# A change to a kernel

A Trainium2 kernel in raw Bass. Each change is traced through the code before it is run; then its result is given, and at the end why.

## The kernel

This version passes the check below. Parts that the changes do not touch are left out, as marked.

~~~python
from contextlib import ExitStack
import concourse.bass as bass
from concourse import mybir
F32 = mybir.dt.float32
F32R = mybir.dt.float32r
BF16 = mybir.dt.bfloat16
I32 = mybir.dt.int32
U32 = mybir.dt.uint32
ALU = mybir.AluOpType
ACT = mybir.ActivationFunctionType
AX = mybir.AxisListType
P = 128
TOPK = 2
LORA_SCALING = 2.0
ROUTED_SCALE = 2.5
def adaln_moe(nc, x, cond, w_base, b_base, lora_a, lora_b, gate_w, w_gate, w_up, w_down,
              sw_gate, sw_up, sw_down, out):
    NB, SEQ, D = x.shape
    E, RANK, _ = lora_a.shape
    F = w_gate.shape[2]
    T = NB * SEQ
    NT = T // P
    K = D // P
    ER = E * RANK
    NS = sw_gate.shape[1] // F
    NE = E + NS
    FULL = F // P
    REST = F - FULL * P
    FC = FULL + 1
    NBLK = (TOPK * T + E * (P - 1)) // P
# ... lines 31 to 41 stand in the diff
    x1_dram = nc.dram_tensor("x1_rows", (T, D), F32, kind="Internal").ap()
    y_dram = nc.dram_tensor("y_slots", (NBLK * P, D), F32, kind="Internal").ap()
    base_dram = nc.dram_tensor("base_rows", (NPRE * P, D), F32, kind="Internal").ap()
    with ExitStack() as ctx:
        def sb(name, shape, dt=F32, where=ctx):
            return where.enter_context(nc.sbuf_tensor(name, shape, dt))
        def sem(name):
# ... lines 49 to 59 stand in the diff
        top_w = [sb(f"top_w{c}", [P, NT]) for c in range(TOPK)]
# ... lines 61 to 66 stand in the diff
            b_h = sb("b_h", [P, DX], F32R, proj)
# ... lines 68 to 74 stand in the diff
            with ExitStack() as raw:
                base_raw = sb("base_raw", [P, K, D], F32, raw)
                a_raw = sb("a_raw", [P, D], F32, raw)
                b_raw = sb("b_raw", [P, K, ER], F32, raw)
                g_raw = sb("g_raw", [E, D], F32, raw)
                gate_t = sb("gate_t", [P, K, E], F32, raw)
# ... lines 81 to 93 stand in the diff
            res = [sb(f"res{i}", [P, D], F32, ffn) for i in range(2)]
            with ExitStack() as route:
                R3 = [P, NT, E]
                with ExitStack() as math:
                    prob = sb("prob", R3, F32, math)
                    prob2 = sb("prob2", R3, F32, math)
# ... lines 100 to 116 stand in the diff
                bbase = sb("bbase", [P, E], F32, route)
                slot_f = sb("slot_f", [P, TOPK, NT], F32, route)
# ... lines 119 to 141 stand in the diff
        s_tx, s_txh, s_txl = sem("s_tx"), sem("s_txh"), sem("s_txl")
        s_main, s_hw, s_thw = sem("s_main"), sem("s_hw"), sem("s_thw")
        s_hwh, s_hwl = sem("s_hwh"), sem("s_hwl")
        s_p, s_x1, s_lg = sem("s_p"), sem("s_x1"), sem("s_lg")
        s_x1st = [sem(f"s_x1st{i}") for i in range(2)]
        s_r, s_exp, s_exp_in, s_gz = sem("s_r"), sem("s_exp"), sem("s_exp_in"), sem("s_gz")
        s_mark, s_rank = sem("s_mark"), sem("s_rank")
        s_hot = sem("s_hot")
        s_perm, s_routed = sem("s_perm"), sem("s_routed")
        def ffn_sems(tag):
            names = "row rt rth rtl G U act g gT gTh gTl D y".split()
            return {n: [sem(f"{tag}_{n}{i}") for i in range(2)] if n == "row" else sem(f"{tag}_{n}")
                    for n in names}
        fp, fe, fs = ffn_sems("pre"), ffn_sems("ex"), ffn_sems("post")
        s_yst = [sem(f"s_yst{i}") for i in range(2)]
        s_idx = sem("s_idx")
        s_bres = [sem(f"s_bres{i}") for i in range(2)]
        s_bout = [sem(f"s_bout{i}") for i in range(2)]
        s_res = [sem(f"s_res{i}") for i in range(2)]
# ... lines 161 to 167 stand in the diff
        def known(i, below):
            return isinstance(i, int) and i < below
# ... lines 170 to 173 left out
        def turns(eng, lo, hi, step, n=2, after=None):
            count = (hi - lo) // n
            if count:
                with eng.Fori(0, count) as j:
                    for u in range(n):
                        step(j * n + (lo + u), (lo + u) % n)
                        if after:
                            after(j, u)
            for i in range(lo + n * count, hi):
# ... lines 183 to 206 stand in the diff
            for c in range(TOPK):
                v.tensor_scalar(row_hot[c][buf][:], iota_row[:], row_of[:, c, bass.ds(t, 1)], None, ALU.is_equal)
# ... lines 209 to 212 left out
        def _(sp):
            sp.dma_start(g_raw[:], gate_w).then_inc(s_cw, 16)
            sp.dma_start(base_raw[:], w_base.rearrange("(k p) c -> p k c", p=P)).then_inc(s_cw, 16)
            sp.dma_start(a_raw[:], lora_a.rearrange("e r c -> (e r) c")).then_inc(s_cw, 16)
# ... lines 217 to 219 left out
            sp.dma_start(bias[:, 0:D], b_base.rearrange("(a o) -> a o", a=1).broadcast_to([P, D])).then_inc(s_cw, 16)
            for k in range(K):
                sp.dma_start(b_col[:, k:k + 1], b_base[k * P:(k + 1) * P].rearrange("(p a) -> p a", a=1)
                             ).then_inc(s_cw, 16)
            for h in range(2):
# ... lines 225 to 272 stand in the diff
                sp.dma_start(rows[par][:], x1_dram[bass.ds(t * P, P), :]).then_inc(s["row"][par], 16)
            def load_res(t, par, done):
                sp.dma_start(res[par][:], x_rows[bass.ds(t * P, P), :]).then_inc(done[par], 16)
# ... lines 276 to 283 stand in the diff
                store_base(t - 2, par)
                load_res(t, par, s_bres)
            turns(sp, 2, NPRE, step_p)
            store_base(NPRE - 2, NPRE % 2)
            store_base(NPRE - 1, (NPRE - 1) % 2)
            def store_y(i, par):
# ... lines 290 to 304 stand in the diff
                load_res(t, t % 2, s_res)
# ... lines 306 to 325 stand in the diff
            def link(ins):
                n_pool[0] += 1
                ins.then_inc(s_pool, 1)
                pool.wait_ge(s_pool, n_pool[0])
            def before_dma():
                pool.tensor_tensor(spare[0:1, 1:2], spare[0:1, 0:1], spare[0:1, 0:1], ALU.add)
            link(pool.memset(spare[:], 0.0))
# ... lines 333 to 349 stand in the diff
            pool.iota(step128[:], pattern=[[P, NT]], base=0, channel_multiplier=0, **small)
            pool.iota(iota_row[:], pattern=[[1, P]], base=0, channel_multiplier=0, **small)
# ... lines 352 to 356 left out
                                    pattern=[[1, P]], channel_multiplier=-1))
            link(pool.memset(upto[:], 1.0))
# ... lines 359 to 364 stand in the diff
                if not known(i, 2):
                    pool.wait_ge(fe["rt"], i - 1)
                pool.tensor_copy(idx[par][:], perm_i[:, bass.ds(i, 1)]).then_inc(s_idx, 1)
# ... lines 368 to 375 left out
            pool.wait_ge(s_yst[0], 16 * ((NBLK + 1) // 2))
            pool.wait_ge(s_yst[1], 16 * (NBLK // 2))
            def gather_y(t, count, to, to_idx, counted, landed):
                for c in range(TOPK):
                    pool.tensor_copy(to_idx[c][:], slot_i[:, c, bass.ds(t, 1)]).then_inc(counted, 1)
                    pool.wait_ge(counted, count + (c + 1))
                    before_dma()
                    pool.indirect_dma_start(to[c][:], None, y_dram,
                                            bass.IndirectOffsetOnAxis(ap=to_idx[c][:, 0:1], axis=0)
                                            ).then_inc(landed, 16)
            def gather_late(t, par):
                if not known(t, NPRE + 2):
# ... lines 388 to 401 stand in the diff
        def pe_turn_g(pe, s, i):
            pe.wait_ge(s["g"], i + 1)
            for c in range(FC):
                mm = pe.transpose(TB[:, c * P:(c + 1) * P], g[:, c * P:(c + 1) * P], ident[:])
            mm.then_inc(s["gT"], 1)
        def pe_gate_up(pe, s, e, rows_ready):
            pe.wait_ge(s["rth"], rows_ready)
            pe.wait_ge(s["rtl"], rows_ready)
            for b, c, name in ((GB, 0, "G"), (UB, F, "U")):
                for k in range(K):
                    wh = gu_h[:, bass.ds(e, 1), k, c:c + F].rearrange("p e f -> p (e f)")
                    wl = gu_l[:, bass.ds(e, 1), k, c:c + F].rearrange("p e f -> p (e f)")
                    mm = three_pass(pe, b[:, 0:F], rt_h[:, k * P:(k + 1) * P], rt_l[:, k * P:(k + 1) * P],
                                    wh, wl, k == 0, k == K - 1)
                mm.then_inc(s[name], 1)
        def pe_turn_rows(pe, s, i, par):
            pe.wait_ge(s["row"][par], half_of(i, par) * 16 + 16)
            for k in range(K):
                mm = pe.transpose(XB[:, k * P:(k + 1) * P], rows[par][:, k * P:(k + 1) * P], ident[:])
            mm.then_inc(s["rt"], 1)
# ... lines 422 to 451 left out
        def dve_rows(v, s, i):
            v.wait_ge(s["rth"], i + 1)
            v.tensor_tensor(rt_l[:], XB[:, 0:D], rt_h[:].bitcast(F32), ALU.subtract).then_inc(s["rtl"], 1)
        def pe_shared(pe, s, u, par, last=False, early=None, late=None):
# ... lines 456 to 474 left out
        def act_shared(sc, s, u, last=False):
            if not known(u, 1):
                act_gt(sc, s, u * 2 - 1)
            act_silu(sc, s, u * 2)
            act_gt(sc, s, u * 2)
            act_silu(sc, s, u * 2 + 1)
            if not last:
                act_rows(sc, s, u + 1)
        @block.tensor
        def _(pe):
# ... lines 485 to 501 left out
            for o in range(K):
                mm = pe.matmul(bank[4][:, 0:E], b_col[:, o:o + 1].broadcast_to([P, P]), gate_t[:, o, :],
# ... lines 504 to 512 stand in the diff
                    pe.wait_ge(s_txh, i + 1)
                    pe.wait_ge(s_txl, i + 1)
                    if not known(i, 4):
                        pe.wait_ge(s_lg, i - 3)
                mm = three_pass(pe, MAIN[par][:, 0:DX + ER], xt_h[par % 2][:, k * P:(k + 1) * P],
                                xt_l[par % 2][:, k * P:(k + 1) * P], wa_h[:, k, :], wa_l[:, k, :],
                                k == 0, k == K - 1)
                if k == K - 1:
                    mm.then_inc(s_main, 1)
            def turn_hw(i):
                pe.wait_ge(s_hw, i + 1)
                pe.transpose(THW[:, 0:P], hw[:], ident[:]).then_inc(s_thw, 1)
# ... lines 525 to 529 left out
            def step(i, par):
                main(i, par, 0)
# ... lines 532 to 538 stand in the diff
            pe.wait_ge(s_cwh, 1)
            pe.wait_ge(s_cwl, 1)
            turn_x(0, 0)
            for i in range(4):
                step(i, i)
# ... lines 544 to 549 stand in the diff
                pe.wait_ge(s_mark, 1)
                W = (NT + 1) * E
                pe.matmul(RANK_B[:, 0:W], tri[:], mark[:].rearrange("p t e -> p (t e)"), start=True, stop=True)
                for t in range(NT):
                    src = mark[:, t:t + 1, :].broadcast_to([P, NT - t, E])
                    mm = pe.matmul(RANK_B[:, (t + 1) * E:W], ones[:], src, start=False, stop=(t == NT - 1),
                                   skip_group_check=True)
                mm.then_inc(s_rank, 1)
            def perm(t, buf):
                pe.wait_ge(s_hot, t + 1)
                for c in range(TOPK):
                    mm = pe.matmul(PERM_B[:, 0:NBLKP], row_hot[c][buf][:], blk_hot[c][buf][:],
                                   start=isinstance(t, int) and t == 0 and c == 0,
                                   stop=isinstance(t, int) and t == NT - 1 and c == TOPK - 1)
                mm.then_inc(s_perm, 1)
            def perm_a(u):
                perm((u - HOT0) * 4, 0)
                perm((u - HOT0) * 4 + 1, 1)
            def perm_b(u):
# ... lines 569 to 585 stand in the diff
            def expert_of(i):
                return pe.value_load(blk_e[0:1, bass.ds(i, 1)], min_val=NS, max_val=NE - 1)
# ... lines 588 to 591 left out
            def e_step(i, par, e_prev, e):
                pe_turn_g(pe, fe, i - 1)
                pe_gate_up(pe, fe, e, i + 1)
                if not (isinstance(i, int) and i == NBLK - 1):
                    pe_turn_rows(pe, fe, i + 1, 1 - par)
                e_down(i - 1, e_prev)
            e0, e1 = expert_of(0), expert_of(1)
            pe.wait_ge(fp["y"], NPRE)
            pe_turn_rows(pe, fe, 0, 0)
# ... lines 601 to 611 stand in the diff
            e_down(NBLK - 1, eb)
            n = NT - NPRE
            pe.wait_ge(fe["y"], NBLK)
# ... lines 615 to 617 left out
            pe_shared(pe, fs, n - 1, (n - 1) % 2, last=True)
# ... lines 619 to 624 stand in the diff
            sc.copy(gate_t[:].rearrange("p k e -> p (k e)"), bank[3][:, 0:K * E]).then_inc(s_gate, 1)
# ... lines 626 to 629 left out
            sc.copy(b_h[:], bank[2][:, 0:DX]).then_inc(s_cwh, 1)
            def a_x(i, par):
                sc.wait_ge(s_tx, i + 1)
                if not known(i, 2):
                    sc.wait_ge(s_main, i - 1)
                sc.copy(xt_h[par % 2][:], TX[:, 0:D]).then_inc(s_txh, 1)
# ... lines 636 to 671 stand in the diff
                sc.wait_ge(s_bout[p], 16 * (NPRE // 2))
            def e_y(i, par):
                sc.wait_ge(fe["D"], i + 1)
                if not known(i, 2):
                    sc.wait_ge(s_yst[par], half_of(i, par) * 16)
                sc.copy(y_sb[par][:], YB[:, 0:D]).then_inc(fe["y"], 1)
            def e_step(i, par):
                act_gt(sc, fe, i - 1)
                act_silu(sc, fe, i)
                if not (isinstance(i, int) and i == NBLK - 1):
                    act_rows(sc, fe, i + 1)
                e_y(i - 1, 1 - par)
# ... lines 684 to 699 left out
        def _(v):
# ... lines 701 to 703 left out
            v.tensor_tensor(b_l[:], bank[2][:, 0:DX], b_h[:].bitcast(F32), ALU.subtract).then_inc(s_cwl, 1)
            def v_x(i, par):
                v.wait_ge(s_txh, i + 1)
                v.tensor_tensor(xt_l[par % 2][:], TX[:, 0:D], xt_h[par % 2][:].bitcast(F32),
                                ALU.subtract).then_inc(s_txl, 1)
            def v_hw(i, par):
                v.wait_ge(s_main, i + 1)
                w = w_tok[:, bass.ds(i, 1), :].rearrange("p t (e r) -> p (t e) r", r=1).broadcast_to([P, E, RANK])
                v.scalar_tensor_tensor(out=hw[:].rearrange("p (e r) -> p e r", e=E),
                                       in0=MAIN[par][:, DX:DX + ER].rearrange("p (e r) -> p e r", e=E),
                                       scalar=LORA_SCALING, in1=w, op0=ALU.mult, op1=ALU.mult).then_inc(s_hw, 1)
            def v_hwl(i):
                v.wait_ge(s_hwh, i + 1)
# ... lines 717 to 725 stand in the diff
                if not known(i, 1):
                    v_hwl(i - 1)
                if not (isinstance(i, int) and i + 1 >= NT):
                    v_x(i + 1, par + 1)
                v_hw(i, par)
                if not known(i, 1):
                    v_x1(i - 1, (par - 1) % 4)
            v_x(0, 0)
            for i in range(4):
                step(i, i)
# ... lines 736 to 741 stand in the diff
                count[0] += 1
                ins.then_inc(s_r, 1)
                v.wait_ge(s_r, count[0])
            def over_e(a):
# ... lines 746 to 751 stand in the diff
                yield "exp"
# ... lines 753 to 797 left out
                yield link(v.tensor_tensor(blk_cmp[:],
                                           iota_blk[0:1, :].rearrange("p (b o) -> p b o", o=1)
                                           .broadcast_to([1, NBLKP, E]),
# ... lines 801 to 808 stand in the diff
                    if next(todo, None) == "exp":
                        break
            def final(s, u, par, counted):
                v.wait_ge(s["D"], u * 2 + 2)
                if not known(u, 2):
                    v.wait_ge(counted[par], half_of(u, par) * 16)
                v.tensor_tensor(y_sb[par][:], YB[:, 0:D], res[par][:], ALU.add).then_inc(s["y"], 1)
            def shared(s, u, par, counted, last=False, mid=None, end=None):
                if not known(u, 1):
                    dve_gt(v, s, u * 2 - 1)
                dve_g(v, s, u * 2)
                if not known(u, 1):
                    final(s, u - 1, 1 - par, counted)
                if mid:
                    mid()
                dve_gt(v, s, u * 2)
                dve_g(v, s, u * 2 + 1)
                if not last:
                    dve_rows(v, s, u + 1)
                if end:
                    end()
            def base_tile(u, par, last=False, mid=None, end=None):
                shared(fp, u, par, s_bout, last, mid, end)
# ... lines 832 to 855 stand in the diff
                dve_g(v, fe, i)
                if not (isinstance(i, int) and i == NBLK - 1):
                    dve_rows(v, fe, i + 1)
# ... lines 859 to 865 left out
            def add_picks(to, picks, t, counted, n):
                for c in range(TOPK):
                    v.scalar_tensor_tensor(out=to[:], in0=picks[c][:], scalar=top_w[c][:, bass.ds(t, 1)],
# ... lines 869 to 894 stand in the diff
def kernel(**inputs):
# ... lines 896 to 909 left out
~~~

## The check

Each version is built for the chip and then run in the instruction-level simulator with its race detector on. The run must end, and the outputs must be finite and agree with the reference within bounds. A version can fail by a data race, a semaphore race, a deadlock, NaN or inf, wrong values, a read of memory that it has not written, or a refusal by the build. The simulator fills memory that was never written with NaN and refuses most reads of bytes that still belong to an earlier tile.

## Change 1, to the kernel above

~~~diff
--- before.py
+++ after.py
@@ -31,11 +31,12 @@
     NBLKP = NBLK + NBLK % 2
     DX = D + E
     HOT0 = 4
-    NPRE = HOT0 + NT // 4
+    HOT1 = HOT0 + NT // 4
+    NPRE = HOT1 + 2
     FIN_A = 3 * NPRE - NT + 2
     RANK_AT = 2
     MATH = 6
-    assert NPRE % 2 == 0 and FIN_A % 2 == 0 and FIN_A >= 2 and NPRE > FIN_A
+    assert HOT1 % 2 == 0 and NPRE % 2 == 0 and FIN_A % 2 == 0 and FIN_A >= 2 and NPRE > FIN_A
     assert SEQ * 2 == P and K == 2 and ER == P and NS == 2 and E == 8 and REST > 0
     x_rows = x.rearrange("b s d -> (b s) d")
     out_rows = out.rearrange("b s d -> (b s) d")
@@ -49,11 +50,12 @@
             return ctx.enter_context(nc.semaphore(name))
         bank = [ctx.enter_context(nc.psum_tensor(f"bank{i}", [P, 512], F32)) for i in range(8)]
         gu_h = sb("gu_h", [P, NE, K, 2 * F], F32R)
+        dn_h = sb("dn_h", [P, NE, FC, D], F32R)
+        with ExitStack() as own:
+            gu_own = sb("gu_own", [P, NE, K, 2 * F], F32, own)
+            dn_own = sb("dn_own", [P, NE, FC, D], F32, own)
         gu_l = sb("gu_l", [P, NE, K, 2 * F], F32R)
-        dn_h = sb("dn_h", [P, NE, FC, D], F32R)
         dn_l = sb("dn_l", [P, NE, FC, D], F32R)
-        gu_raw = sb("gu_raw", [P, K, 2 * F])
-        dn_raw = sb("dn_raw", [P, FC, D])
         ident = sb("ident", [P, P])
         spare = sb("spare", [1, 4])
         logits = sb("logits", [P, NT, E])
@@ -61,6 +63,21 @@
         slot_i = sb("slot_i", [P, TOPK, NT], I32)
         perm_i = sb("perm_i", [P, NBLKP], I32)
         blk_e = sb("blk_e", [1, NBLKP], I32)
+        blk_pack = sb("blk_pack", [1, NBLKP], I32)
+        rows = [sb(f"rows{i}", [P, D]) for i in range(2)]
+        rt_h = sb("rt_h", [P, D], F32R)
+        rt_l = sb("rt_l", [P, D], F32R)
+        act = sb("act", [P, F])
+        g = sb("g", [P, FC * P])
+        down_e = sb("down_e", [P, E])
+        tri = sb("tri", [P, P], BF16)
+        ones = sb("ones", [P, P], BF16)
+        step128 = sb("step128", [P, NT])
+        upto = sb("upto", [P, E, E])
+        iota_row = sb("iota_row", [P, P])
+        iota_blk = sb("iota_blk", [P, NBLKP])
+        tok_id = sb("tok_id", [P, NT])
+        mark = sb("mark", [P, NT + 1, E], BF16)
         with ExitStack() as proj:
             wa_h = sb("wa_h", [P, K, DX + ER], F32R, proj)
             wa_l = sb("wa_l", [P, K, DX + ER], F32R, proj)
@@ -68,7 +85,7 @@
             b_l = sb("b_l", [P, DX], F32R, proj)
             bias = sb("bias", [P, DX], F32, proj)
             w_tok = sb("w_tok", [P, NT, E], F32, proj)
-            xin = [sb(f"xin{i}", [P, D], F32, proj) for i in range(2)]
+            xin = [sb(f"xin{i}", [P, 2, D], F32, proj) for i in range(2)]
             hw = sb("hw", [P, ER], F32, proj)
             hw_h = sb("hw_h", [P, P], F32R, proj)
             hw_l = sb("hw_l", [P, P], F32R, proj)
@@ -81,13 +98,8 @@
                 b_col = sb("b_col", [P, K], F32, raw)
             xt_h = [sb(f"xt_h{i}", [P, D], F32R, proj) for i in range(2)]
             xt_l = [sb(f"xt_l{i}", [P, D], F32R, proj) for i in range(2)]
-            x1 = [sb(f"x1_{i}", [P, D], F32, proj) for i in range(2)]
+            x1 = [sb(f"x1_{i}", [P, 2, D], F32, proj) for i in range(2)]
         with ExitStack() as ffn:
-            rows = [sb(f"rows{i}", [P, D], F32, ffn) for i in range(2)]
-            rt_h = sb("rt_h", [P, D], F32R, ffn)
-            rt_l = sb("rt_l", [P, D], F32R, ffn)
-            act = sb("act", [P, F], F32, ffn)
-            g = sb("g", [P, FC * P], F32, ffn)
             gt_h = sb("gt_h", [P, FC * P], F32R, ffn)
             gt_l = sb("gt_l", [P, FC * P], F32R, ffn)
             y_sb = [sb(f"y_sb{i}", [P, D], F32, ffn) for i in range(2)]
@@ -100,17 +112,11 @@
                     pos = sb("pos", R3, F32, math)
                     tmp = sb("tmp", R3, BF16, math)
                     hot = [sb(f"hot{c}", R3, BF16, math) for c in range(TOPK)]
-                    mark = sb("mark", [P, NT + 1, E], BF16, math)
                     over = sb("over", [P, E, NT], BF16, math)
                 row_hot = [[sb(f"row_hot{c}_{i}", [P, P], F32R, route) for i in range(4)] for c in range(TOPK)]
                 blk_hot = [[sb(f"blk_hot{c}_{i}", [P, NBLKP], F32R, route) for i in range(4)] for c in range(TOPK)]
                 red = sb("red", [P, NT], F32, route)
                 top_v = [sb(f"top_v{c}", [P, NT], F32, route) for c in range(TOPK)]
-                down_e = sb("down_e", [P, E], F32, route)
-                tri = sb("tri", [P, P], BF16, route)
-                ones = sb("ones", [P, P], BF16, route)
-                step128 = sb("step128", [P, NT], F32, route)
-                upto = sb("upto", [P, E, E], F32, route)
                 ee = sb("ee", [P, E, E], F32, route)
                 nb = sb("nb", [P, E], F32, route)
                 bend = sb("bend", [P, E], F32, route)
@@ -119,23 +125,21 @@
                 part_i = sb("part_i", [P, TOPK, NT], I32, route)
                 blk_of = sb("blk_of", [P, TOPK, NT], F32, route)
                 row_of = sb("row_of", [P, TOPK, NT], F32, route)
-                iota_row = sb("iota_row", [P, P], F32, route)
-                iota_blk = sb("iota_blk", [P, NBLKP], F32, route)
-                tok_id = sb("tok_id", [P, NT], F32, route)
                 blk_cmp = sb("blk_cmp", [1, NBLKP, E], BF16, route)
                 blk_ef = sb("blk_ef", [1, NBLKP], F32, route)
+                pack_f = sb("pack_f", [1, NBLKP], F32, route)
             idx = [sb(f"idx{i}", [P, 1], I32, ffn) for i in range(2)]
             pick = [[sb(f"pick{c}_{i}", [P, D], F32, ffn) for i in range(2)] for c in range(TOPK)]
             pidx = [[sb(f"pidx{c}_{i}", [P, 1], I32, ffn) for i in range(2)] for c in range(TOPK)]
-            e_res = sb("e_res", [P, D], F32, ffn)
-            e_pick = [sb(f"e_pick{c}", [P, D], F32, ffn) for c in range(TOPK)]
-            e_pidx = [sb(f"e_pidx{c}", [P, 1], I32, ffn) for c in range(TOPK)]
+            e_res = [sb(f"e_res{i}", [P, D], F32, ffn) for i in range(2)]
+            e_pick = [[sb(f"e_pick{c}_{i}", [P, D], F32, ffn) for i in range(2)] for c in range(TOPK)]
+            e_pidx = [[sb(f"e_pidx{c}_{i}", [P, 1], I32, ffn) for i in range(2)] for c in range(TOPK)]
         s_ident = sem("s_ident")
         s_const = sem("s_const")
         s_cw = sem("s_cw")
         s_cwt, s_gate, s_cwf = sem("s_cwt"), sem("s_gate"), sem("s_cwf")
         s_cwh, s_cwl = sem("s_cwh"), sem("s_cwl")
-        s_raw = [sem(f"s_raw{u}") for u in range(3)]
+        s_raw = [sem(f"s_raw{u}") for u in range(2)]
         s_whi, s_wlo = sem("s_whi"), sem("s_wlo")
         s_pool = sem("s_pool")
         s_xin = [sem(f"s_xin{i}") for i in range(2)]
@@ -161,7 +165,8 @@
         s_pick = [sem(f"s_pick{i}") for i in range(2)]
         s_pidx, s_mix = sem("s_pidx"), sem("s_mix")
         s_out = [sem(f"s_out{i}") for i in range(2)]
-        s_eres, s_epick, s_epidx, s_emix, s_eout = (sem(f"s_e{n}") for n in "res pick pidx mix out".split())
+        s_epidx, s_emix = sem("s_epidx"), sem("s_emix")
+        s_eres, s_epick, s_eout = ([sem(f"s_e{n}{i}") for i in range(2)] for n in "res pick out".split())
         block = ctx.enter_context(nc.Block())
         TX, MAIN, THW = bank[0], bank[1:5], bank[5]
         XB, GB, UB, TB, YB, RANK_B, PERM_B = bank[0], bank[1], bank[2], bank[3], bank[4], bank[6], bank[7]
@@ -183,24 +188,23 @@
                 step(i, i % n)
         def with_early(eng, step):
             def one(m, par):
-                step(m, par, m)
+                step(m, par, m, par)
             one(0, 0)
             one(1, 1)
             turns(eng, 2, FIN_A, one)
-            with eng.Fori(0, NPRE - FIN_A) as j:
-                step(j * 2 + FIN_A, 0, None)
-                step(j * 2 + (FIN_A + 1), 1, j + FIN_A)
+            with eng.Fori(0, (NPRE - FIN_A) // 2) as j:
+                for d in range(2):
+                    step(j * 4 + (FIN_A + 2 * d), 0, j * 2 + (FIN_A + d), d)
+                    step(j * 4 + (FIN_A + 2 * d + 1), 1, None, None)
         def half_of(i, par):
             return i // 2 if isinstance(i, int) else (i - par % 2) // 2
+        def quarter_of(i, par):
+            return i // 4 if isinstance(i, int) else (i - par) // 4
         def weight_parts(e):
             for k in range(K):
-                yield (gu_raw[:, k, :], gu_h[:, bass.ds(e, 1), k, :].rearrange("p e f -> p (e f)"),
-                       gu_l[:, bass.ds(e, 1), k, :].rearrange("p e f -> p (e f)"))
-            yield (dn_raw[:, 0:FULL, :].rearrange("p c d -> p (c d)"),
-                   dn_h[:, bass.ds(e, 1), 0:FULL, :].rearrange("p e c d -> p (e c d)"),
-                   dn_l[:, bass.ds(e, 1), 0:FULL, :].rearrange("p e c d -> p (e c d)"))
-            yield (dn_raw[0:REST, FULL, :], dn_h[0:REST, bass.ds(e, 1), FULL, :].rearrange("p e d -> p (e d)"),
-                   dn_l[0:REST, bass.ds(e, 1), FULL, :].rearrange("p e d -> p (e d)"))
+                yield tuple(w[:, bass.ds(e, 1), k, :].rearrange("p e f -> p (e f)") for w in (gu_own, gu_h, gu_l))
+            yield tuple(w[:, bass.ds(e, 1), 0:FULL, :].rearrange("p e c d -> p (e c d)") for w in (dn_own, dn_h, dn_l))
+            yield tuple(w[0:REST, bass.ds(e, 1), FULL, :].rearrange("p e d -> p (e d)") for w in (dn_own, dn_h, dn_l))
         def hots(v, t, buf):
             if not known(t, 4):
                 v.wait_ge(s_perm, t - 3)
@@ -225,48 +229,22 @@
                 sp.dma_start(w_tok[h * SEQ:(h + 1) * SEQ, :, :],
                              cond.rearrange("(a t h) e -> h a t e", a=1, h=2)[h].broadcast_to([SEQ, NT, E])
                              ).then_inc(s_cw, 16)
-            def load_x(i, par):
-                if not known(i, 2):
-                    sp.wait_ge(s_tx, i - 1)
-                sp.dma_start(xin[par % 2][:], x_rows[bass.ds(i * P, P), :]).then_inc(s_xin[par % 2], 16)
-            def store_x1(i, par):
-                sp.wait_ge(s_x1, i + 1)
-                sp.dma_start(x1_dram[bass.ds(i * P, P), :], x1[par % 2][:]).then_inc(s_x1st[par % 2], 16)
-            def load_unit(n, u):
-                shared = isinstance(n, int) and n < NS
-                e = n - NS
-                if not (isinstance(n, int) and n == 0):
-                    sp.wait_ge(s_wlo, n * 4 - (3 if u == 0 else 2 if u == 1 else 0))
-                if u < K:
-                    for w, sw, c in ((w_gate, sw_gate, 0), (w_up, sw_up, F)):
-                        src = (sw[u * P:(u + 1) * P, n * F:(n + 1) * F] if shared else
-                               w[bass.ds(e, 1), u * P:(u + 1) * P, :].rearrange("e p f -> (e p) f"))
-                        sp.dma_start(gu_raw[:, u, c:c + F], src).then_inc(s_raw[u], 16)
-                else:
-                    src = (sw_down[n * F:(n + 1) * F, :] if shared else
-                           w_down[bass.ds(e, 1)].rearrange("e f d -> (e f) d"))
-                    sp.dma_start(dn_raw[:, 0:FULL, :],
-                                 src[0:FULL * P, :].rearrange("(c p) d -> p c d", p=P)).then_inc(s_raw[2], 16)
-                    sp.dma_start(dn_raw[0:REST, FULL, :], src[FULL * P:F, :]).then_inc(s_raw[2], 16)
+            def load_x(q, buf):
+                if not known(q, 2):
+                    sp.wait_ge(s_tx, q * 2 - 2)
+                sp.dma_start(xin[buf][:], x_rows[bass.ds(q * (2 * P), 2 * P), :].rearrange("(t p) d -> p t d", p=P)
+                             ).then_inc(s_xin[buf], 16)
+            def store_x1(q, buf):
+                sp.wait_ge(s_x1, q * 2 + 2)
+                sp.dma_start(x1_dram[bass.ds(q * (2 * P), 2 * P), :].rearrange("(t p) d -> p t d", p=P),
+                             x1[buf][:]).then_inc(s_x1st[buf], 16)
+            def step_a(q, buf):
+                load_x(q, buf)
+                store_x1(q - 2, buf)
             load_x(0, 0)
             load_x(1, 1)
-            for u in range(3):
-                load_unit(0, u)
-            def step_a(i, par):
-                load_x(i, par)
-                store_x1(i - 2, par)
-            for i in (2, 3):
-                step_a(i, i)
-            for u in range(3):
-                load_unit(1, u)
-            turns(sp, 4, NT, step_a, 4, lambda j, u: load_unit(j + NS, u) if u < 3 else None)
-            for n in range(NS + (NT - 4) // 4, NE):
-                for u in range(3):
-                    load_unit(n, u)
-            store_x1(NT - 2, NT % 2)
-            store_x1(NT - 1, (NT - 1) % 2)
-            for i in range(2):
-                sp.wait_ge(s_x1st[i], 16 * (NT // 2))
+            turns(sp, 2, NT // 2, step_a)
+            store_x1(NT // 2 - 2, 0)
             def load_rows(s, t, par, first):
                 if not known(t, first + 2):
                     sp.wait_ge(s["rt"], t - (first + 1))
@@ -276,8 +254,13 @@
             def store_base(t, par):
                 sp.wait_ge(fp["y"], t + 1)
                 sp.dma_start(base_dram[bass.ds(t * P, P), :], y_sb[par][:]).then_inc(s_bout[par], 16)
+            sp.wait_ge(s_x1st[0], 16)
             for t in range(2):
                 load_rows(fp, t, t, 0)
+            store_x1(NT // 2 - 1, 1)
+            for p in range(2):
+                sp.wait_ge(s_x1st[p], 16 * (NT // 4))
+            for t in range(2):
                 load_res(t, t, s_bres)
             def step_p(t, par):
                 load_rows(fp, t, par, 0)
@@ -290,15 +273,16 @@
                 sp.wait_ge(fe["y"], i + 1)
                 sp.dma_start(y_dram[bass.ds(i * P, P), :], y_sb[par][:]).then_inc(s_yst[par], 16)
             turns(sp, 0, NBLK - 1, store_y)
-            def store_out(t, par):
-                sp.wait_ge(fs["y"], t - (NPRE - 1))
-                sp.dma_start(out_rows[bass.ds(t * P, P), :], y_sb[par][:]).then_inc(s_out[par], 16)
-            def load_base(q):
-                if not known(q, 1):
-                    sp.wait_ge(s_emix, q * 2)
-                    sp.dma_start(out_rows[bass.ds((q - 1) * P, P), :], e_res[:]).then_inc(s_eout, 16)
-                    sp.wait_ge(s_eout, q * 16)
-                sp.dma_start(e_res[:], base_dram[bass.ds(q * P, P), :]).then_inc(s_eres, 16)
+            def store_out(u, par, ready):
+                sp.wait_ge(*ready)
+                sp.dma_start(out_rows[bass.ds((u + NPRE) * P, P), :], y_sb[par][:]).then_inc(s_out[par], 16)
+            def store_early(q, par):
+                sp.wait_ge(s_emix, q * 2 + 2)
+                sp.dma_start(out_rows[bass.ds(q * P, P), :], e_res[par][:]).then_inc(s_eout[par], 16)
+            def load_base(q, par):
+                if not known(q, 2):
+                    sp.wait_ge(s_eout[par], half_of(q, par) * 16)
+                sp.dma_start(e_res[par][:], base_dram[bass.ds(q * P, P), :]).then_inc(s_eres[par], 16)
             sp.wait_ge(fe["rt"], NBLK)
             for t in range(NPRE, NPRE + 2):
                 load_rows(fs, t, t % 2, NPRE)
@@ -306,20 +290,22 @@
             store_y(NBLK - 1, (NBLK - 1) % 2)
             for i in range(2):
                 sp.wait_ge(s_bout[i], 16 * (NPRE // 2))
-            def step_s(m, par, q):
+            def step_s(m, par, q, q_par):
                 load_rows(fs, m + (NPRE + 2), par, NPRE)
+                sp.wait_ge(fs["y"], m + 1)
+                load_res(m + (NPRE + 2), par, s_res)
                 if q is not None:
-                    load_base(q)
-                store_out(m + NPRE, par)
-                load_res(m + (NPRE + 2), par, s_res)
+                    load_base(q, q_par)
+                store_out(m, par, (s_mix, m * 2 + 2))
+                if q is not None:
+                    store_early(q, q_par)
             with_early(sp, step_s)
-            store_out(NT - 2, NT % 2)
-            sp.wait_ge(s_emix, NPRE * 2)
-            sp.dma_start(out_rows[(NPRE - 1) * P:NPRE * P, :], e_res[:]).then_inc(s_eout, 16)
-            store_out(NT - 1, (NT - 1) % 2)
+            n = NT - NPRE
+            store_out(n - 2, n % 2, (s_mix, 2 * n - 2))
+            store_out(n - 1, (n - 1) % 2, (fs["y"], n))
             for i in range(2):
-                sp.wait_ge(s_out[i], 16 * ((NT - NPRE) // 2))
-            sp.wait_ge(s_eout, 16 * NPRE)
+                sp.wait_ge(s_out[i], 16 * (n // 2))
+                sp.wait_ge(s_eout[i], 16 * (NPRE // 2))
         @block.gpsimd
         def _(pool):
             n_pool = [0]
@@ -333,17 +319,6 @@
             link(pool.memset(ident[:], 1.0))
             pool.affine_select(out=ident[:], in_=ident[:], compare_op=ALU.is_equal, fill=0.0, base=0,
                                pattern=[[-1, P]], channel_multiplier=1).then_inc(s_ident, 1)
-            def low_parts(n):
-                for part, (raw_ap, hi, lo) in enumerate(weight_parts(n)):
-                    pool.wait_ge(s_whi, n * 4 + part + 1)
-                    pool.tensor_tensor(lo, raw_ap, hi.bitcast(F32), ALU.subtract).then_inc(s_wlo, 1)
-            for n in range(NS):
-                low_parts(n)
-            with pool.Fori(NS, NE) as n:
-                low_parts(n)
-            pool.wait_ge(s_lg, NT)
-            for p in range(2):
-                pool.wait_ge(s_x1st[p], 16 * (NT // 2))
             small = dict(allow_small_or_imprecise_dtypes=True)
             pool.memset(g[:, F:], 0.0).then_inc(s_gz, 1)
             pool.iota(down_e[:], pattern=[[-1, E]], base=E, channel_multiplier=0, **small)
@@ -359,6 +334,14 @@
             link(pool.affine_select(out=upto[:], in_=upto[:], compare_op=ALU.is_ge, fill=0.0, base=0,
                                     pattern=[[1, E], [-1, E]], channel_multiplier=0))
             pool.memset(mark[:, NT, :], 0.0).then_inc(s_const, 1)
+            def low_parts(n):
+                for part, (own_ap, hi, lo) in enumerate(weight_parts(n)):
+                    pool.wait_ge(s_whi, n * 4 + part + 1)
+                    pool.tensor_tensor(lo, own_ap, hi.bitcast(F32), ALU.subtract).then_inc(s_wlo, 1)
+            for n in range(NS):
+                low_parts(n)
+            with pool.Fori(NS, NE) as n:
+                low_parts(n)
             pool.wait_ge(s_routed, 1)
             pool.wait_ge(fp["rt"], NPRE)
             def gather(i, par):
@@ -388,14 +371,14 @@
                     pool.wait_ge(s_mix, (t - (NPRE + 1)) * 2)
                 gather_y(t, (t - NPRE) * 2, [pick[c][par] for c in range(TOPK)],
                          [pidx[c][par] for c in range(TOPK)], s_pidx, s_pick[par])
-            def gather_early(q):
-                if not known(q, 1):
-                    pool.wait_ge(s_emix, q * 2)
-                gather_y(q, q * 2, e_pick, e_pidx, s_epidx, s_epick)
-            def step_y(m, par, q):
+            def gather_early(q, par):
+                if not known(q, 2):
+                    pool.wait_ge(s_emix, q * 2 - 2)
+                gather_y(q, q * 2, [pick[par] for pick in e_pick], [pi[par] for pi in e_pidx], s_epidx, s_epick[par])
+            def step_y(m, par, q, q_par):
+                if q is not None:
+                    gather_early(q, q_par)
                 gather_late(m + (NPRE + 2), par)
-                if q is not None:
-                    gather_early(q)
             gather_late(NPRE, 0)
             gather_late(NPRE + 1, 1)
             with_early(pool, step_y)
@@ -504,9 +487,9 @@
                                start=(o == 0), stop=(o == K - 1))
             mm.then_inc(s_cwf, 1)
             def turn_x(i, par):
-                pe.wait_ge(s_xin[par % 2], half_of(i, par) * 16 + 16)
+                pe.wait_ge(s_xin[par // 2], quarter_of(i, par) * 16 + 16)
                 for k in range(K):
-                    mm = pe.transpose(TX[:, k * P:(k + 1) * P], xin[par % 2][:, k * P:(k + 1) * P], ident[:])
+                    mm = pe.transpose(TX[:, k * P:(k + 1) * P], xin[par // 2][:, par % 2, k * P:(k + 1) * P], ident[:])
                 mm.then_inc(s_tx, 1)
             def main(i, par, k):
                 if k == 0:
@@ -532,7 +515,7 @@
                 if not known(i, 1):
                     turn_hw(i - 1)
                 if not (isinstance(i, int) and i + 1 >= NT):
-                    turn_x(i + 1, par + 1)
+                    turn_x(i + 1, (par + 1) % 4)
                 main(i, par, 1)
                 if not known(i, 1):
                     lora_out(i - 1, (par - 1) % 4)
@@ -544,6 +527,7 @@
             turns(pe, 4, NT - 1, step, 4)
             step(NT - 1, (NT - 1) % 4)
             turn_hw(NT - 1)
+            pe_turn_rows(pe, fp, 0, 0)
             lora_out(NT - 1, (NT - 1) % 4)
             def rank():
                 pe.wait_ge(s_const, 1)
@@ -569,17 +553,15 @@
                 perm((u - HOT0) * 4 + 2, 2)
                 perm((u - HOT0) * 4 + 3, 3)
             pe.wait_ge(s_wlo, 4 * NS)
-            pe.wait_ge(s_lg, NT)
+            pe.wait_ge(s_lg, NT - 2)
             pe.wait_ge(s_gz, 1)
-            pe_turn_rows(pe, fp, 0, 0)
             for u in range(HOT0):
                 pe_shared(pe, fp, u, u % 2, early=rank if u == RANK_AT else None)
             pe_shared(pe, fp, HOT0, HOT0 % 2, late=lambda: perm_a(HOT0))
-            turns(pe, HOT0 + 1, NPRE - 1, lambda u, par: pe_shared(
+            turns(pe, HOT0 + 1, HOT1, lambda u, par: pe_shared(
                 pe, fp, u, par, early=lambda: perm_b(u - 1), late=lambda: perm_a(u)))
-            pe_shared(pe, fp, NPRE - 1, (NPRE - 1) % 2, last=True, early=lambda: perm_b(NPRE - 2),
-                      late=lambda: perm_a(NPRE - 1))
-            perm_b(NPRE - 1)
+            for u in range(HOT1, NPRE):
+                pe_shared(pe, fp, u, u % 2, last=(u == NPRE - 1), early=(lambda: perm_b(u - 1)) if u == HOT1 else None)
             pe_shared_end(pe, fp, NPRE)
             pe.wait_ge(s_routed, 1)
             pe.wait_ge(s_wlo, 4 * NE)
@@ -601,11 +583,12 @@
             pe_gate_up(pe, fe, e0, 1)
             pe_turn_rows(pe, fe, 1, 1)
             e_step(1, 1, e0, e1)
-            assert (NBLK - 3) % 2 == 0
-            with pe.Fori(0, (NBLK - 3) // 2) as j:
-                ea, eb, ec = (expert_of(j * 2 + (1 + d)) for d in range(3))
-                e_step(j * 2 + 2, 0, ea, eb)
-                e_step(j * 2 + 3, 1, eb, ec)
+            assert (NBLK - 3) % 4 == 0
+            with pe.Fori(0, (NBLK - 3) // 4) as j:
+                word = pe.value_load(blk_pack[0:1, bass.ds(j * 4 + 1, 1)], min_val=0, max_val=E ** 5 - 1)
+                es = [((word >> (3 * d)) & (E - 1)) + NS for d in range(5)]
+                for d in range(4):
+                    e_step(j * 4 + (2 + d), d % 2, es[d], es[d + 1])
             ea, eb = expert_of(NBLK - 2), expert_of(NBLK - 1)
             e_step(NBLK - 1, (NBLK - 1) % 2, ea, eb)
             pe_turn_g(pe, fe, NBLK - 1)
@@ -619,6 +602,23 @@
             pe_shared_end(pe, fs, n)
         @block.scalar
         def _(sc):
+            def load_gu(n):
+                shared = isinstance(n, int) and n < NS
+                for w, sw, c in ((w_gate, sw_gate, 0), (w_up, sw_up, F)):
+                    src = (sw[:, n * F:(n + 1) * F].rearrange("(k p) f -> p k f", p=P) if shared else
+                           w[bass.ds(n - NS, 1)].rearrange("e (k p) f -> p (e k) f", p=P))
+                    sc.dma_start(gu_own[:, bass.ds(n, 1), :, c:c + F].rearrange("p e k f -> p (e k) f"),
+                                 src).then_inc(s_raw[0], 16)
+            def load_dn(n):
+                shared = isinstance(n, int) and n < NS
+                src = (sw_down[n * F:(n + 1) * F, :] if shared else
+                       w_down[bass.ds(n - NS, 1)].rearrange("e f d -> (e f) d"))
+                sc.dma_start(dn_own[:, bass.ds(n, 1), 0:FULL, :].rearrange("p e c d -> p (e c) d"),
+                             src[0:FULL * P, :].rearrange("(c p) d -> p c d", p=P)).then_inc(s_raw[1], 16)
+                sc.dma_start(dn_own[0:REST, bass.ds(n, 1), FULL, :].rearrange("p e d -> p (e d)"),
+                             src[FULL * P:F, :]).then_inc(s_raw[1], 16)
+            load_gu(0)
+            load_dn(0)
             sc.wait_ge(s_ident, 1)
             sc.activation(spare[0:1, 2:3], ident[0:1, 0:1], ACT.Silu)
             sc.wait_ge(s_cwt, 1)
@@ -636,36 +636,52 @@
             def a_hw(i):
                 sc.wait_ge(s_thw, i + 1)
                 sc.copy(hw_h[:], THW[:, 0:P]).then_inc(s_hwh, 1)
-            def high_parts(n, u):
-                sc.wait_ge(s_raw[u], n * 32 + 32)
-                for p, (raw_ap, hi, _) in enumerate(weight_parts(n)):
+            def high_parts(n, u, last=False):
+                if u == 0:
+                    sc.wait_ge(s_raw[0], n * 32 + 32)
+                if u == K:
+                    sc.wait_ge(s_raw[1], n * 32 + 32)
+                for p, (own_ap, hi, _) in enumerate(weight_parts(n)):
                     if p == u or (u == K and p > K):
-                        sc.copy(hi, raw_ap).then_inc(s_whi, 1)
+                        sc.copy(hi, own_ap).then_inc(s_whi, 1)
+                if not last and u == K - 1:
+                    load_gu(n + 1)
+                if not last and u == K:
+                    load_dn(n + 1)
             def step(i, par):
                 if not known(i, 1):
                     a_hw(i - 1)
                 if not (isinstance(i, int) and i + 1 >= NT):
                     a_x(i + 1, par + 1)
             a_x(0, 0)
-            for i in range(4):
-                step(i, i)
-                if i < 3:
-                    high_parts(0, i)
-            for u in range(3):
-                high_parts(1, u)
-            n_turns = (NT - 1 - 4) // 4
-            turns(sc, 4, NT - 1, step, 4, lambda j, u: high_parts(j + 2, u - 1) if u else None)
-            step(NT - 1, (NT - 1) % 4)
+            for n in range(NS):
+                for u in range(4):
+                    step(4 * n + u, u)
+                    if u <= K:
+                        high_parts(n, u)
+            with sc.Fori(NS, NT // 4 - 1) as n:
+                for u in range(4):
+                    step(n * 4 + u, u)
+                    if u <= K:
+                        high_parts(n, u)
+            n_proj = NT // 4
+            for u in range(4):
+                step(NT - 4 + u, u)
+                if u <= K:
+                    high_parts(n_proj - 1, u)
             a_hw(NT - 1)
-            for n in range(NS + n_turns, NE):
-                for u in range(3):
-                    high_parts(n, u)
             act_rows(sc, fp, 0)
+            def high_all(n):
+                for u in range(K + 1):
+                    high_parts(n, u, last=(n == NE - 1))
             act_shared(sc, fp, 0)
+            high_all(n_proj)
             sc.wait_ge(s_exp_in, 1)
             sc.activation(prob[:], pos[:], ACT.Exp).then_inc(s_exp, 1)
-            act_shared(sc, fp, 1)
-            turns(sc, 2, NPRE - 1, lambda u, par: act_shared(sc, fp, u))
+            for u in range(1, NE - n_proj):
+                act_shared(sc, fp, u)
+                high_all(n_proj + u)
+            turns(sc, NE - n_proj, NPRE - 1, lambda u, par: act_shared(sc, fp, u))
             act_shared(sc, fp, NPRE - 1, last=True)
             act_gt(sc, fp, 2 * NPRE - 1)
             for p in range(2):
@@ -717,9 +733,9 @@
                 v.tensor_tensor(hw_l[:], THW[:, 0:P], hw_h[:].bitcast(F32), ALU.subtract).then_inc(s_hwl, 1)
             def v_x1(i, par):
                 v.wait_ge(s_p, i + 1)
-                if not known(i, 2):
-                    v.wait_ge(s_x1st[par % 2], half_of(i, par) * 16)
-                v.tensor_tensor(x1[par % 2][:], MAIN[par][:, 0:D], bias[:, 0:D], ALU.add).then_inc(s_x1, 1)
+                if not known(i, 4) and par % 2 == 0:
+                    v.wait_ge(s_x1st[par // 2], quarter_of(i, par) * 16)
+                v.tensor_tensor(x1[par // 2][:, par % 2, :], MAIN[par][:, 0:D], bias[:, 0:D], ALU.add).then_inc(s_x1, 1)
                 v.tensor_tensor(logits[:, bass.ds(i, 1), :].rearrange("p t e -> p (t e)"), MAIN[par][:, D:DX],
                                 bias[:, D:DX], ALU.add).then_inc(s_lg, 1)
             def step(i, par):
@@ -736,6 +752,7 @@
             turns(v, 4, NT - 1, step, 4)
             step(NT - 1, (NT - 1) % 4)
             v_hwl(NT - 1)
+            dve_rows(v, fp, 0)
             v_x1(NT - 1, (NT - 1) % 4)
             count = [0]
             def link(ins):
@@ -746,6 +763,8 @@
                 return a[:].rearrange("p (t o) -> p t o", o=1).broadcast_to([P, NT, E])
             def routing():
                 v.wait_ge(s_const, 1)
+                for p in range(2):
+                    v.wait_ge(s_x1st[p], 16 * (NT // 4))
                 v.wait_ge(s_lg, NT)
                 yield link(v.tensor_reduce(red[:], logits[:], AX.X, ALU.max))
                 yield v.tensor_tensor(pos[:], logits[:], over_e(red), ALU.subtract).then_inc(s_exp_in, 1)
@@ -801,8 +820,16 @@
                                            bend[0:1, :].rearrange("p (o e) -> p o e", o=1).broadcast_to([1, NBLKP, E]),
                                            ALU.is_ge))
                 yield link(v.tensor_reduce(blk_ef[:], blk_cmp[:], AX.X, ALU.add))
-                yield link(v.tensor_scalar(blk_ef[:], blk_ef[:], float(E - 1), float(NS), ALU.min, ALU.add))
-                yield link(v.tensor_copy(blk_e[:], blk_ef[:]))
+                yield link(v.tensor_scalar(blk_ef[:], blk_ef[:], float(E - 1), None, ALU.min))
+                yield link(v.tensor_scalar(blk_e[:], blk_ef[:], float(NS), None, ALU.add))
+                W = NBLKP - 4
+                yield link(v.tensor_copy(pack_f[:, 0:W], blk_ef[:, 4:NBLKP]))
+                for d in (3, 2, 1, 0):
+                    yield link(v.scalar_tensor_tensor(out=pack_f[:, 0:W], in0=pack_f[:, 0:W], scalar=float(E),
+                                                      in1=blk_ef[:, d:d + W], op0=ALU.mult, op1=ALU.add))
+                yield link(v.tensor_copy(blk_pack[:, 0:W], pack_f[:, 0:W]))
+            def wait_x(u, par):
+                v.wait_ge(s_bres[par], half_of(u, par) * 16 + 16)
             todo = routing()
             def some(n):
                 for _ in range(n):
@@ -832,24 +859,24 @@
             def hot_pair(u, k):
                 for q in range(2):
                     hots(v, (u - HOT0) * 4 + (2 * k + q), 2 * k + q)
-            some(2)
-            v.wait_ge(s_bres[0], 16)
-            v.wait_ge(s_bres[1], 16)
-            dve_rows(v, fp, 0)
             for u in range(HOT0):
-                if u > 1:
-                    v.wait_ge(s_bres[u % 2], (u // 2) * 16 + 16)
+                if u:
+                    wait_x(u - 1, 1 - u % 2)
                 base_tile(u, u % 2, mid=lambda: some(MATH), end=lambda: some(MATH))
             some(100)
-            def hot_tile(u, par, last=False):
-                v.wait_ge(s_bres[par], half_of(u, par) * 16 + 16)
-                base_tile(u, par, last, mid=lambda: hot_pair(u, 0), end=lambda: hot_pair(u, 1))
+            def hot_tile(u, par):
+                wait_x(u - 1, 1 - par)
+                base_tile(u, par, mid=lambda: hot_pair(u, 0), end=lambda: hot_pair(u, 1))
             hot_tile(HOT0, HOT0 % 2)
-            turns(v, HOT0 + 1, NPRE - 1, hot_tile)
-            hot_tile(NPRE - 1, (NPRE - 1) % 2, last=True)
+            turns(v, HOT0 + 1, HOT1, hot_tile)
+            def list_out():
+                v.wait_ge(s_perm, NT)
+                v.tensor_copy(perm_i[:], PERM_B[:, 0:NBLKP]).then_inc(s_routed, 1)
+            for u in range(HOT1, NPRE):
+                wait_x(u - 1, 1 - u % 2)
+                base_tile(u, u % 2, last=(u == NPRE - 1), mid=list_out if u == HOT1 else None)
             dve_gt(v, fp, 2 * NPRE - 1)
-            v.wait_ge(s_perm, NT)
-            v.tensor_copy(perm_i[:], PERM_B[:, 0:NBLKP]).then_inc(s_routed, 1)
+            wait_x(NPRE - 1, (NPRE - 1) % 2)
             final(fp, NPRE - 1, (NPRE - 1) % 2, s_bout)
             def e_step(i, par):
                 dve_gt(v, fe, i - 1)
@@ -869,26 +896,36 @@
                                            in1=to[:], op0=ALU.mult, op1=ALU.add).then_inc(counted, 1)
                     if c == 0:
                         v.wait_ge(counted, n + 1)
-            def mix(u, par):
-                v.wait_ge(s_res[par], half_of(u, par) * 16 + 16)
+            def mix(u, par, to):
                 v.wait_ge(s_pick[par], half_of(u, par) * 32 + 32)
-                add_picks(res[par], [pick[c][par] for c in range(TOPK)], u + NPRE, s_mix, u * 2)
-            def mix_early(q):
-                v.wait_ge(s_eres, q * 16 + 16)
-                v.wait_ge(s_epick, q * 32 + 32)
-                add_picks(e_res, e_pick, q, s_emix, q * 2)
-            def out_tile(u, par, q=None, last=False):
+                add_picks(to, [pick[c][par] for c in range(TOPK)], u + NPRE, s_mix, u * 2)
+            def mix_early(q, par):
+                v.wait_ge(s_eres[par], half_of(q, par) * 16 + 16)
+                v.wait_ge(s_epick[par], half_of(q, par) * 32 + 32)
+                add_picks(e_res[par], [e_pick[c][par] for c in range(TOPK)], q, s_emix, q * 2)
+            def out_tile(m, par, q, q_par):
                 def end():
-                    mix(u, par)
+                    v.wait_ge(fs["y"], m + 1)
+                    mix(m, par, y_sb[par])
                     if q is not None:
-                        mix_early(q)
-                shared(fs, u, par, s_out, last, end=end)
+                        mix_early(q, q_par)
+                v.wait_ge(s_res[par], half_of(m, par) * 16 + 16)
+                shared(fs, m + 1, 1 - par, s_out, end=end)
             dve_rows(v, fs, 0)
-            out_tile(0, 0)
-            with_early(v, lambda m, par, q: out_tile(m + 1, 1 - par, q))
+            shared(fs, 0, 0, s_out)
+            v.wait_ge(s_yst[0], 16 * ((NBLK + 1) // 2))
+            v.wait_ge(s_yst[1], 16 * (NBLK // 2))
+            with_early(v, out_tile)
             n = NT - NPRE
-            out_tile(n - 1, (n - 1) % 2, last=True)
+            def end():
+                v.wait_ge(fs["y"], n - 1)
+                mix(n - 2, n % 2, y_sb[n % 2])
+                v.wait_ge(s_res[(n - 1) % 2], (n - 1) // 2 * 16 + 16)
+                mix(n - 1, (n - 1) % 2, res[(n - 1) % 2])
+            v.wait_ge(s_res[n % 2], (n - 2) // 2 * 16 + 16)
+            shared(fs, n - 1, (n - 1) % 2, s_out, last=True, end=end)
             dve_gt(v, fs, 2 * n - 1)
+            v.wait_ge(s_mix, 2 * n)
             final(fs, n - 1, (n - 1) % 2, s_out)
 _INS = ['x', 'cond_8', 'L0_cond_W_base', 'L0_cond_b_base', 'L0_cond_As', 'L0_cond_Bs', 'L0_ffn_gate_w',
         'L0_ffn_w_gate', 'L0_ffn_w_up', 'L0_ffn_w_down', 'L0_ffn_sw_gate', 'L0_ffn_sw_up', 'L0_ffn_sw_down']
~~~

### Trace

1. Hunks in order.
- Constants: `HOT1`, and `NPRE = HOT1 + 2`.
- SBUF: `gu_own`/`dn_own` replace the raw staging and close before `gu_l`/`dn_l`. `rows`, `rt_*`, `act`, `g`, the constants and `mark` move to the outer stack. `xin`/`x1` hold two tiles. `blk_pack` and `pack_f` are new; `e_res`, `e_pick`, `e_pidx` are doubled.
- Semaphores: two `s_raw`; paired `s_eres`, `s_epick`, `s_eout`.
- Helpers: `with_early`, `quarter_of`, `weight_parts`.
- SP: paired x loads and x1 stores, early row loads, new final order.
- Pool: constants before `low_parts`; gather order.
- PE: `turn_x` indices, early `pe_turn_rows`, `s_lg` at NT-2, packed expert ids.
- ACT: weight DMAs and the high split.
- DVE: `v_x1`, `dve_rows` early, routing waits, packing, `list_out`, `mix` into `y_sb`.

2. Sizes. FIN_A = 20 - NT/4, and the asserts need NT/4 even and at least 8. `high_all(n_proj)` below NE = 10 then gives NT = 32, HOT1 = 12, NPRE = 14, FIN_A = 12, n = 18, NBLK = 9208//128 = 71, NBLKP = 72. The assert `(NBLK - 3) % 4` holds: 68. F is not printed, so no SBUF total can be formed; the outer stack grows by roughly what the raw staging gives back.

3. Does `gu_own` alias anything but its own low part? `own` allocates gu then dn and closes; `gu_l`, `dn_l` follow with equal shapes and 4-byte elements, so each lies exactly on its partner. ACT reads `own_ap`, increments `s_whi`; Pool waits `n * 4 + part + 1` and writes the same bytes it reads, elementwise. The DMA for n+1 lands in another expert's bytes. Later allocations lie past both. The unfilled rows REST.. of chunk FULL are read by neither part.

4. Can `s_raw` be met by mixed increments? `high_parts(n,0)` waits n*32+32 before `load_gu(n + 1)` is issued at u = 1; `load_dn(n + 1)` follows the wait at u = 2. Only one pair per semaphore is in flight. Experts: ints 0, 1; Fori 2..6; int 7; `high_all(8)`, `high_all(9)` with last. Steps run 0..7, 8..27, 28..31. Every expert is loaded once. Merging `(e k)` is regular, stride K*P*F in DRAM and K*2F in SBUF; `(e c)` has e of size 1, a grouping of the kind `dn_h` already uses. ACT is an HWDGE issuer and these are plain copies.

5. x pairs. `load_x(2)` waits s_tx ≥ 2, so tiles 0 and 1 are out of xin[0]. `turn_x(4,0)` waits s_xin[0] ≥ 32; tile 31, par 3, waits s_xin[1] ≥ 128, the eighth load. `v_x1(4)` waits s_x1st[0] ≥ 16 before overwriting `x1[0]`, and store 2 waits s_x1 ≥ 6, hence follows that completion. So store 2 cannot fill store 0's count. Odd tiles share the buffer opened by their even partner.

6. Does the tail of the projection deadlock? SP: store 14 (s_x1 ≥ 30), s_x1st[0] ≥ 16, load rows 0 and 1, then store 15 (s_x1 ≥ 32). PE: `turn_hw(31)`, turn rows 0, `lora_out(31)`. ACT: `a_hw(31)`, `act_rows(0)`. DVE: `v_hwl(31)`, `dve_rows(0)`, `v_x1(31)`. Each wait is supplied before its supplier needs the result. Rows 0 and 1 are in pair 0, already landed.

7. PSUM under `s_lg ≥ 30`: tiles 28 and 29 have left banks 1 and 2, which GB and UB take. Tiles 30 and 31 still hold banks 3 and 4. TB is written after `s["g"] ≥ 1`, and `dve_g(0)` follows both `v_x1` calls on DVE's FIFO; YB comes later still. Bank 0 was released by the s_txh/s_txl waits of main(31). The Trainium skill's PSUM page makes two engines in one bank and quadrant an error; these waits keep them apart.

8. Overlays on proj. `gt_h`/`gt_l` take bytes 0..3072 at FC = 3, inside `wa_h` (3136); their writers wait gT, which follows every projection matmul. `res` is loaded after both s_x1st totals reach 128. `y_sb` is first written by `final(0)` after `wait_x(0)`. Routing buffers follow the new s_x1st waits. `bias` is last read by the logits add, covered by s_lg ≥ 32. The constants Pool writes early now have permanent bytes.

9. Routing order: mid of tile 0 runs reduce, subtract, "exp" and breaks; ACT reaches Exp after `act_shared(0)` and `high_all(8)`, while DVE waits only at end of tile 0. Eighteen items precede tile 2, as before, so rank keeps its place.

10. Hot tiles: u = 4..11 cover t = 0..31; `perm_b(11)` ends with t = 31 as an int, so stop is set. `list_out` at mid of tile 12 waits s_perm ≥ 32, supplied by early of tile 12. Could PE reach early only after `dve_gt(24)`, past mid? The body of `pe_shared` is left out; this stays open. Its name and its pairing with late put it in the first half, but no printed line closes it.

11. Packing: blk[j] + 8·blk[j+1] + … + 4096·blk[j+4], at most 32767, exact in fp32. W = 68; the last index read is 16*4+1 = 65. Block i = 4j+2+d takes es[d], es[d+1] = experts of i-1 and i. Each packing link waits on itself, and `s_routed` follows. Whether register expressions take `>>` and `&` is not shown by the printed lines.

12. Final phase: m = 0..11, then 12..15 with q = 12, 13, giving 16 = n-2 steps and 14 early tiles. `final(m)` waits s_out half(m)*16; `mix` waits fs y ≥ m+1, then writes `y_sb`; SP stores at s_mix ≥ 2m+2. The expert stores from `y_sb` are closed by DVE's s_yst waits, 576 and 560. `load_res` comes after fs y ≥ m+1. The last res loads bring each s_res to 144, matching.

13. Early buffers: gather(2) waits s_emix ≥ 2, so picks of q = 0 are consumed; `load_base(2)` waits s_eout[0] ≥ 16. Step 12: SP loads base 12 before waiting s_mix 26; Pool gathers early 12 first; DVE mixes 12 then early 12. No cycle. Totals: s_eout 7*16 each, s_out 9*16 each.

14. Tail: `final(16)` waits s_out[0] ≥ 128, eight stores. mix(17) goes into res[1] and `s_mix ≥ 36` precedes final(17). Its store waits fs y ≥ 18. The sums are the same up to order.

15. Weighing. No printed line leads to a fault. The riskiest new access is Pool writing `gu_l` over `gu_own`, closed by `pool.wait_ge(s_whi, n * 4 + part + 1)`. The remaining doubts are the hidden position of early, the register shift and SBUF room. The forecast is a pass.

Verdict before the run: it passes the check (chance of passing: 77 in 100).

### Result

The version passed the check.

## Why change 1 passed

A near version failed with a data race:

~~~text
RaceCondition: Single-core race (core 0)
WRITE(y_sb0) without proper synchronization with prior op READ(y_sb0) that updates s_yst0 to 576, but this WRITE only waited on s_yst0 >= 560. The prior op is SDMA packets on HWDGE queue of SP (qSPDynamicHW) engines 0,1,2,3,4,5,6,7,8,9,10,11,12,13,14,15 (#158 on engine 0).
Prior Instruction I-226 :  SP DMACopy wait:S[ex_y]>=71 out=[dt.float32@y_slots_set+2293760:[[256, 128], [1, 256]]] in=[dt.float32@y_sb0_set:[[256, 128], [1, 256]]] queue=qSPDynamicHW mode=Copy oob_is_err=True cce_op=AluOpType.bypass single_packet=False ant_dge_precooked=True  update:S[s_yst0]+=16
[cut]
~~~

From that version to this one:

~~~diff
--- before.py
+++ after.py
@@ -914,4 +914,6 @@
             dve_rows(v, fs, 0)
             shared(fs, 0, 0, s_out)
+            v.wait_ge(s_yst[0], 16 * ((NBLK + 1) // 2))
+            v.wait_ge(s_yst[1], 16 * (NBLK // 2))
             with_early(v, out_tile)
             n = NT - NPRE
~~~

The fragile place is the first shared-expert output after the expert phase. `store_y(NBLK - 1, …)` may still read `y_sb[0]` for block 70 when DVE reaches `final` for tile 0, which writes `y_sb[0]`. There `known(u, 2)` skips the `counted` wait. The two added waits on `s_yst` close this: 16·36 = 576 for buffer 0 and 16·35 = 560 for buffer 1.

The near version lacks exactly those lines. Its message names block 70's store (`ex_y` >= 71, raising `s_yst0` to 576) and a write that had seen only 560. That value matches ACT's `e_y` wait for block 70, 35·16. The writer's line is cut; it is likely `final(fs, 0, …)`.

In the kernel before the change, `out_tile(0, 0)` ran `mix` before the first `final`. Its `s_pick[0]` wait followed Pool's gather, which Pool issued only after its own `s_yst` waits. The change moves `mix(0)` behind `final(0)`, so that protection comes too late. `s_res` does not replace it, since the first two `load_res` calls are issued before the last `store_y`.

The message gives the checker's rule: the overwriting write must be synchronized with the reading DMA, here by a wait, its own or one it follows through another engine, for the count that this DMA raises. The Trainium skill's DMA page agrees that only the full increment shows a DMA finished.

On a chip. No chip run of this version is shown, and a pass in the simulator leaves that open.

The trace in hindsight. The forecast was right. Step 12 decided it: "closed by DVE's s_yst waits, 576 and 560" is the line that the near version lacks, though the step did not say that `mix(0)` used to give this order.

Step 9 is false in "Eighteen items precede tile 2": three yields run up to and including "exp", then 6+6+6, so 21; eighteen follow "exp". Its "as before" holds.

Step 15 ranked the `gu_l` overlay as riskiest; the near run points to `y_sb`. Step 8's "at FC = 3" was a guess, since F is not printed.

Step 10 rested on the left-out body of `pe_shared`, and step 9 on a left-out exp wait. The pass settles, for the simulator, those orders, the register `>>` and `&`, and SBUF room.

To carry over. When a change moves a consuming step behind the first write to a reused buffer, check which wait inside that step had covered the previous phase's last DMA read, and compare the awaited count with that DMA's final total, above all where a `known` guard skips the wait on the first trips.
